# A change to a kernel

A Trainium2 kernel in raw Bass. Each change is traced through the code before it is run; then its result is given, and at the end why.

## The inputs

From the reference program:

~~~python
kernel_name = 'mk_sandwich_d1_jaxref_r8_e04fa8'
_drawn_inputs = setup_inputs
def setup_inputs(seed: int=0):
    np.random.seed(seed)
    _w = jnp.asarray
    def _L0_attn_setup():
        import jax, jax.numpy as jnp
        import numpy as np
        DIM = 256
        HIDDEN = 256
        HEADS = 4
        HD = HIDDEN // HEADS
        EPS = 1e-06
        BATCH = 4
        SEQ = 256
        key = jax.random.key(seed)
        k0, k1, k2, k3 = jax.random.split(key, 4)
        s = 0.02
        x = jax.random.normal(k0, (BATCH, SEQ, DIM), dtype=jnp.float32)
        W_in = jax.random.normal(k1, (HIDDEN, DIM), dtype=jnp.float32) * s
        W_gate = jax.random.normal(k2, (4 * HIDDEN, HIDDEN), dtype=jnp.float32) * s
        b_gate = jnp.zeros((4 * HIDDEN,), dtype=jnp.float32)
        rms_w = jnp.ones((HD,), dtype=jnp.float32)
        W_out = jax.random.normal(k3, (DIM, HIDDEN), dtype=jnp.float32) * s
        return {'x': x, 'W_in': W_in, 'W_gate': W_gate, 'b_gate': b_gate, 'rms_w': rms_w, 'W_out': W_out}
    _L0_attn_in = _L0_attn_setup()
    def _L0_ffn_setup():
        import jax, jax.numpy as jnp
        import numpy as np
        ALPHA = 1.702
        LIMIT = 7.0
        TOP_K = 4
        B, S, H = (1, 128, 256)
        E, D = (16, 256)
        key = jax.random.key(seed)
        ks = jax.random.split(key, 7)
        s = 0.02
        return {'hidden_states': jax.random.normal(ks[0], (B, S, H), dtype=jnp.float32), 'router_weight': jax.random.normal(ks[1], (E, H), dtype=jnp.float32) * s, 'router_bias': jax.random.normal(ks[2], (E,), dtype=jnp.float32) * s, 'gate_up_proj': jax.random.normal(ks[3], (E, H, 2 * D), dtype=jnp.float32) * s, 'gate_up_proj_bias': jax.random.normal(ks[4], (E, 2 * D), dtype=jnp.float32) * s, 'down_proj': jax.random.normal(ks[5], (E, D, H), dtype=jnp.float32) * s, 'down_proj_bias': jax.random.normal(ks[6], (E, H), dtype=jnp.float32) * s}
    _L0_ffn_in = _L0_ffn_setup()
    _d = {'L0_attn_x': _L0_attn_in['x'], 'L0_attn_W_in': _L0_attn_in['W_in'], 'L0_attn_W_gate': _L0_attn_in['W_gate'], 'L0_attn_b_gate': _L0_attn_in['b_gate'], 'L0_attn_rms_w': _L0_attn_in['rms_w'], 'L0_attn_W_out': _L0_attn_in['W_out'], 'L0_ffn_router_weight': _L0_ffn_in['router_weight'], 'L0_ffn_router_bias': _L0_ffn_in['router_bias'], 'L0_ffn_gate_up_proj': _L0_ffn_in['gate_up_proj'], 'L0_ffn_gate_up_proj_bias': _L0_ffn_in['gate_up_proj_bias'], 'L0_ffn_down_proj': _L0_ffn_in['down_proj'], 'L0_ffn_down_proj_bias': _L0_ffn_in['down_proj_bias']}
    _x0 = _d['L0_attn_x']
    _d['L0_attn_x'] = jax.random.normal(jax.random.fold_in(jax.random.key(seed), 1), (16, 256, 256), dtype=_x0.dtype)
    del _x0
    return _d
def setup_inputs(seed=0):
    import zlib
    import numpy as np
    out = dict(_drawn_inputs(seed))
    spreads = {'L0_attn_b_gate': (0.0, 0.1), 'L0_attn_rms_w': (1.0, 0.2)}
    factors = {}
    for name, (base, spread) in spreads.items():
        noise = np.random.default_rng([zlib.crc32(name.encode()), seed]).standard_normal(out[name].shape)
        drawn = base * np.exp(spread * noise) if base else spread * noise
        out[name] = jnp.asarray(drawn.astype(out[name].dtype))
    for name, factor in factors.items():
        out[name] = (out[name] * factor).astype(out[name].dtype)
    return out
~~~

## The kernel

This version passes the check below. Parts that the changes do not touch are left out, as marked.

~~~python
import concourse.bass as bass
from concourse import mybir
from contextlib import ExitStack
import numpy as np
P = 128
BATCH, SEQ, DIM = 16, 256, 256
TOKENS = BATCH * SEQ
HEADS, HD = 4, 64
PAIRS = 2
KT = DIM // P
BLK = 512
BT = BLK // P
NBLK = TOKENS // BLK
NTILE = TOKENS // P
GATES = 4 * DIM
CHUNKS = GATES // P
E, TOPK, FF = 16, 4, 256
ROW = DIM + 2 * E
REGION = TOKENS + P
PAD0 = E * REGION
ZROWS = TOKENS * TOPK
TILES = -(-(ZROWS + E * (P - 1)) // P)
UN = 6
TURNS = -(-TILES // UN)
TILES = TURNS * UN
# ... lines 26 to 31 stand in the diff
LATE = 6
EARLY_SPLIT = 10
X_BITS, A_BITS = 11, 9
PER_TURN = 96
C_IDENT, C_HALF, C_IOTA, C_BASE, C_DEST, C_SEL = 0, 128, 130, 146, 162, 178
C_TILE = C_SEL + 8 * P
# ... lines 38 to 40 left out
C_LEN = C_DUMP + UN
B_TRI, B_ONE, B_PICK = 0, 128, 256
B_LEN = B_PICK + E * P
def constants():
# ... lines 45 to 50 left out
    c[:, C_DEST:C_DEST + BT * TOPK] = (TOPK * (P * np.arange(BT)[None, :, None] + p[:, None, None])
                                       + np.arange(TOPK)).reshape(P, -1)
# ... lines 53 to 59 left out
    c[:, C_PAD + DIM:C_PAD + DIM + E] = 2 * ZROWS
    c[:, C_DUMP:C_DUMP + UN] = ZROWS + P * np.arange(UN) + p[:, None]
# ... lines 62 to 68 left out
class Link:
    def __init__(self, eng, sem):
        self.eng, self.sem, self.n, self.turn = eng, sem, 0, 0
    def __call__(self, ins, apart=False):
        ins.then_inc(self.sem, 1)
        self.n += 1
        self.eng.wait_ge(self.sem, self.n + self.turn)
        if apart:
            self.eng.nop(nofuse=True)
    def send(self, ins):
        ins.then_inc(self.sem, 1)
        self.n += 1
        return self.n + self.turn
    def wait(self, count):
        self.eng.wait_ge(self.sem, count)
    def start(self, i, per):
        self.turn, self.per, self.first = i * per, per, self.n
    def stop(self, turns):
        assert self.n - self.first == self.per, (self.n - self.first, self.per)
        self.n, self.turn = self.first + self.per * turns, 0
def build(nc, x, w_in, w_gate, b_gate, rms_w, w_out, w_router, b_router, w_gu, b_gu, w_dn, b_dn,
# ... lines 90 to 97 left out
    with ctx:
        def sb(name, shape, dt=f32):
            return ctx.enter_context(nc.sbuf_tensor(name, shape, dt))
        def sem(name):
            return ctx.enter_context(nc.semaphore(name))
        routed = nc.dram_tensor("routed", [PAD0 + P, ROW], f32, kind="Internal").ap()
        expert_out = nc.dram_tensor("expert_out", [ZROWS + UN * P, DIM], f32, kind="Internal").ap()
        X = sb("X", [P, NTILE, DIM])
        W = sb("W", [P, (PARTS + 2) * PART])
        K = sb("K", [P, C_LEN])
        KB = sb("KB", [P, B_LEN], bf16)
        Wd = sb("Wd", [P, NTILE, E])
        bias_src = sb("bias_src", [P, 2 * FF])
        bias_gu = sb("bias_gu", [P, 2 * FF], bf16)
        Bdn = sb("Bdn", [E, DIM])
# ... lines 113 to 116 left out
        arena = sb("arena", [P, 12080])
        PS = ctx.enter_context(nc.psum_tensor("PS", [P, 8, 512], f32))
        W16 = W[:, :].bitcast(f16)
        KBf = W[:, 0:B_LEN]
        ident = K[:, C_IDENT:C_IDENT + P]
        triB, oneB = KB[:, B_TRI:B_TRI + P], KB[:, B_ONE:B_ONE + P]
        at = [0]
        def cut(n, parts=P):
            lo = at[0]
            at[0] += n
            assert at[0] <= 12080
            return arena[0:parts, lo:lo + n]
        WcT = cut(KT * GATES).rearrange("p (k g) -> p k g", k=KT)
        WoT = cut(PAIRS * DIM).rearrange("p (k g) -> p k g", k=PAIRS)
        WrT = cut(KT * E).rearrange("p (k g) -> p k g", k=KT)
        xn = cut(BT * DIM).rearrange("p (j d) -> p j d", j=BT)
        xT = cut(KT * BLK).rearrange("p (k t) -> p k t", k=KT)
        stage = at[0]
        g_o = [cut(PAIRS * BLK).rearrange("p (k t) -> p k t", k=PAIRS) for _ in range(2)]
        cell = [cut(PAIRS * BLK).rearrange("p (k t) -> p k t", k=PAIRS) for _ in range(2)]
        WgT = arena[:, stage:stage + KT * GATES].rearrange("p (k g) -> p k g", k=KT)
        WiT = arena[:, stage + KT * GATES:stage + KT * GATES + KT * DIM].rearrange("p (k g) -> p k g", k=KT)
# ... lines 139 to 144 stand in the diff
        at[0] = 0
        xg = [cut(ROW) for _ in range(UN)]
        xh, xl, ah, al = [[cut(DIM // 2).bitcast(f16).rearrange("p (k t) -> p k t", k=KT) for _ in range(2)]
                          for _ in range(4)]
        gate = [cut(FF) for _ in range(2)]
        up = [cut(FF) for _ in range(2)]
        sg = [cut(FF) for _ in range(2)]
        glu = [cut(FF) for _ in range(2)]
        act_ = [cut(FF) for _ in range(2)]
        yb = [cut(DIM) for _ in range(UN)]
        dst = [cut(1).bitcast(u32) for _ in range(UN)]
# ... lines 156 to 168 stand in the diff
            sat[0] += n
            assert sat[0] <= 1024
            v = small[0:parts, lo:lo + n]
            return v if dt == f32 else v.bitcast(dt)
        bG = tiny(CHUNKS)
        rmsw = tiny(1)
        bR = tiny(E)
        mv1 = tiny(NTILE * 2).rearrange("p (j s) -> p j s", s=2)
        r1 = tiny(NTILE)
        nv, na, nb_, ny = tiny(NTILE), tiny(NTILE), tiny(NTILE), tiny(NTILE)
# ... lines 179 to 181 left out
        mr1 = tiny(NTILE)
        rs = tiny(BT + BT * HEADS)
        r2, mr2, mr3 = tiny(BT), tiny(BT), tiny(BT)
# ... lines 185 to 188 left out
        topf = tiny(BT * TOPK).rearrange("p (j s) -> p j s", s=TOPK)
        wexp = tiny(BT * TOPK).rearrange("p (j s) -> p j s", s=TOPK)
        wsum = tiny(BT)
        dest = tiny(BT * TOPK).rearrange("p (j s) -> p j s", s=TOPK)
        slotf = tiny(BT * TOPK).rearrange("p (j s) -> p j s", s=TOPK)
        slot = [tiny(BT * TOPK, i32) for _ in range(2)]
        cnt_col, nt_col, dl_col, end_col = [tiny(1, parts=E) for _ in range(4)]
        cnt_i = tiny(1, i32, parts=E)
        ssq = tiny(PARTS)
        peak, peak_all, expo = tiny(1), tiny(1), tiny(1, i32)
        w_scale = [tiny(1), tiny(1)]
        gu_one, gu_inv, act_scale, y_inv = tiny(1), tiny(1), tiny(1), tiny(1)
        gu_hi, gu_lo = tiny(1), tiny(1)
        oh = sb("oh", [P, BT, TOPK, E])
        prod = sb("prod", [P, BT, TOPK, E])
        slot_e = sb("slot_e", [P, BT, E])
        chosen = sb("chosen", [P, BT, E], bf16)
        before = sb("before", [P, E], bf16)
# ... lines 207 to 212 left out
        scale_ready, high_done, low_done = sem("scale_ready"), sem("high_done"), sem("low_done")
        s_x = [sem(f"s_x{b}") for b in range(2)]
        bias_zero, bias_in, bias_done = sem("bias_zero"), sem("bias_in"), sem("bias_done")
# ... lines 216 to 221 left out
        y_mm, r2_ready, yn_ready = sem("y_mm"), sem("r2_ready"), sem("yn_ready")
        r1_ready, r3_ready = sem("r1_ready"), sem("r3_ready")
        x2_ready, x2T_mm, x2T_ready = sem("x2_ready"), sem("x2T_mm"), sem("x2T_ready")
        log_mm, wdiff, wexp_ready = sem("log_mm"), sem("wdiff"), sem("wexp_ready")
        chosen_ready, rank_mm, before_ready = sem("chosen_ready"), sem("rank_mm"), sem("before_ready")
# ... lines 227 to 233 stand in the diff
        tr_mm, xh_ready, xl_ready, gu_mm = sem("tr_mm"), sem("xh_ready"), sem("xl_ready"), sem("gu_mm")
        gate_ready, sg_ready, act_ready = sem("gate_ready"), sem("sg_ready"), sem("act_ready")
        aT_mm, ah_ready, al_ready, y2_mm = sem("aT_mm"), sem("ah_ready"), sem("al_ready"), sem("y2_mm")
# ... lines 237 to 243 stand in the diff
        rz_ready, yz_ready, yo_ready = sem("rz_ready"), sem("yz_ready"), sem("yo_ready")
        out_sent, ws_ready = sem("out_sent"), sem("ws_ready")
        block = ctx.enter_context(nc.Block())
        x_v = x.rearrange("(n p) d -> p n d", p=P)
        out_v = out.rearrange("(n p) d -> p n d", p=P)
        def steps(eng, step, link=None, per=0):
            step(0, 0), step(1, 1)
            turns = (NBLK - 3) // 2
            with eng.Fori(0, turns) as i:
# ... lines 253 to 258 left out
            for s in range(2 + 2 * turns, NBLK + 2):
                step(s, s)
        def experts(eng, first, n):
            _, values = nc.values_load_multi_w_load_instructions(
                tab_e[0:1, ds(first, n)], engines=[eng], min_val=0, max_val=E - 1,
                skip_runtime_bounds_check_because="the table holds counts, capped at the last expert")
            return values
        def tiles(eng, step, link=None, per=0, name=None):
            def run(first, lo, hi, at, i=None):
                known = experts(name, at, min(hi, TILES) - first) if name else None
                for uj in range(lo, hi):
                    j = uj if i is None else UN * i + uj
                    if name:
                        step(j, uj, i, known[uj - first] if uj - first < len(known) else None,
                             known[uj - 3 - first] if uj - 3 >= first else None)
                    else:
                        step(j, uj, i)
            run(0, 0, UN + 2, 0)
            with eng.Fori(0, TURNS - 2) as i:
                if link:
                    link.start(i, per)
                run(UN - 1, UN + 2, 2 * UN + 2, UN * i + (UN - 1), i)
            if link:
                link.stop(TURNS - 2)
            run(TILES - UN - 1, TILES - UN + 2, TILES + 3, TILES - UN - 1)
        def source(c):
            return W[:, ds((c + 2) * PART, PART)]
        def halves(c, down):
            both = W16[:, ds(c * (2 * PART), 2 * PART)].rearrange("p (e h x) -> p h e x", e=2 if down else 1, h=2)
            return both[:, 0, :, :], both[:, 1, :, :]
        def on(s0, lag):
            return 0 <= s0 - lag < NBLK
        @block.sync
        def _(sp):
# ... lines 293 to 299 stand in the diff
            def load_x(b):
                sp.dma_start(X[:, BT * b:BT * (b + 1), :], x_v[:, BT * b:BT * (b + 1), :]).then_inc(s_x[b % 2], 16)
            sp.dma_start(WiT, w_in).then_inc(s_gate, 16)
            sp.dma_start(WgT, w_gate).then_inc(s_gate, 16)
            load_x(0)
# ... lines 305 to 312 left out
            for b in range(2, NBLK):
# ... lines 314 to 317 left out
            def load_weights(lo, hi, done):
                w, first = (w_gu, 0) if lo < PARTS_GU else (w_dn, PARTS_GU)
                sp.dma_start(W[:, (lo + 2) * PART:(hi + 2) * PART],
                             w[:, (lo - first) * PART:(hi - first) * PART]).then_inc(done, 16)
            for c in range(0, PARTS - LATE, 2):
                load_weights(c, c + 2, s_moe)
            sp.wait_ge(bias_zero, 1)
            for part in range(3):
                sp.dma_start(bias_src[32 * part:32 * part + E, :], b_gu).then_inc(bias_in, 16)
            sp.wait_ge(y_mm, NBLK)
            for c in range(PARTS - LATE, PARTS - 2, 2):
                load_weights(c, c + 2, s_late)
            sp.wait_ge(log_mm, NBLK)
            load_weights(PARTS - 2, PARTS, s_last)
            sp.wait_ge(tab_ready, 1)
            pad = K[:, C_PAD:C_PAD + ROW]
            for e in range(E):
                first = sp.value_load(tab_pad[0:1, e:e + 1], min_val=e * REGION, max_val=e * REGION + TOKENS)
                sp.dma_start(routed[ds(first, P), :], pad).then_inc(pad_sent, 16)
            sp.dma_start(routed[PAD0:PAD0 + P, :], pad).then_inc(pad_sent, 16)
            sp.wait_ge(pad_sent, 16 * (E + 1))
            for b in range(2):
                sp.wait_ge(rows_sent[b], 16 * BT * TOPK * NBLK // 2)
# ... lines 341 to 343 left out
            for u in range(UN):
                load_tile(u, u)
            with sp.Fori(1, TURNS) as i:
                for u in range(UN):
                    sp.wait_ge(tr_mm, UN * i + (u + 1 - UN))
                    sp.wait_ge(dst_ready, UN * i + (u + 1 - UN))
                    load_tile(UN * i + u, u)
            for u in range(UN):
                sp.wait_ge(y_sent[u], 16 * TURNS)
# ... lines 353 to 364 stand in the diff
            mm = nc.tensor.matmul
            pe.wait_ge(s_gate, 16 * 2)
            for n in range(2):
                for m in range(KT):
                    for k in range(KT):
# ... lines 370 to 378 left out
            def gates(t, c, first):
                if c == 0:
                    pe.wait_ge(xT_ready, 2 * t + 2)
                if first or c >= 2:
# ... lines 383 to 407 left out
            def out_product(t):
                pe.wait_ge(h_ready, t + 1)
                for j in range(BT):
                    for q in range(PAIRS):
                        last = mm(PS[:, 4 + j // 2, (j % 2) * DIM:(j % 2 + 1) * DIM], hT[:, q, j * P:(j + 1) * P],
# ... lines 413 to 441 left out
            def step(s, s0, i=None):
                new, mid, old = on(s0, 0), on(s0, 1), on(s0, 2)
                for c in range(CHUNKS):
                    if new:
                        gates(s, c, s0 > 0)
# ... lines 447 to 450 left out
                    if c == 3 and s0 == NBLK:
                        pe.wait_ge(gate_act, 8 * NBLK)
                        peaks(0)
                    if c == 4 and mid:
                        rms_spread(s - 1, s0 > 1)
                    if c == 4 and old:
                        transposes_x2(s - 2, rows[s0 % 2])
# ... lines 458 to 463 left out
                if on(s0, -1):
# ... lines 465 to 471 left out
            pe.wait_ge(before_ready, NBLK + 1)
# ... lines 473 to 481 left out
            pe.wait_ge(bias_done, 1)
            pe.wait_ge(low_done, PARTS + 2)
            def tile_transposes(j, uj, i):
                pe.wait_ge(xg_in[uj % UN], 16 * (uj // UN + 1) if i is None else 16 * i + 16 * (uj // UN + 1))
# ... lines 486 to 537 left out
            def combine(g, b, more=True):
                pe.wait_ge(sT_ready, g + 1)
                pe.wait_ge(yz_ready, g + 1)
# ... lines 541 to 546 left out
                for h in range(2):
                    pe.wait_ge(zz_ready, 2 * g + (h + 1))
                    mm(PS[:, 2 + 2 * b + h, :], ident, zz[h], start=False, stop=True).then_inc(zz_free, 1)
# ... lines 550 to 556 left out
        def _(act):
# ... lines 558 to 567 left out
            def gate_chunk(t, c, s0):
# ... lines 569 to 571 left out
                if c == 6 and s0 >= 2:
                    act.wait_ge(h_ready, t - 1)
                act.wait_ge(gate_mm, 8 * t + (c + 1))
                nc.scalar.activation((g_c, g_i, g_f, g_o[s0 % 2])[kind][:, q, :], PS[:, 2 + c % 2, :],
                                     ACT.Exp if kind == 1 else ACT.Tanh, bias=bG[:, c:c + 1],
                                     scale=1.0 if kind < 2 else 0.5).then_inc(gate_act, 1)
                if c == 5:
                    act.wait_ge(gate_act, 8 * t + 6)
                    copy(g_f, g_f, bias=0.5, scale=0.5).then_inc(f_ready, 1)
            def norm_x(t):
                for j in range(BT):
                    n = ds(BT * t + j, 1)
                    last = nc.scalar.activation(xn[:, j, :], X[:, n, :].rearrange("p n d -> p (n d)"), ACT.Identity,
                                                bias=mr1[:, n], scale=r1[:, n])
                last.then_inc(xn_ready, 1)
            def norm_x1(t, par):
                act.wait_ge(r3_ready, t + 1)
                act.wait_ge(rows_free, t + 1)
                for j in range(BT):
                    last = nc.scalar.activation(rows[par][:, j, 0:DIM],
                                                X[:, ds(BT * t + j, 1), :].rearrange("p n d -> p (n d)"),
                                                ACT.Identity, bias=mr3[:, j:j + 1], scale=rs[:, j:j + 1])
                last.then_inc(x2_ready, 1)
            def square(t, par, later):
# ... lines 596 to 598 left out
                nc.scalar.activation(csq, cell[par], ACT.Square).then_inc(csq_ready, 1)
# ... lines 600 to 602 left out
            def tanh_c(t):
                act.wait_ge(cn_ready, t + 1)
                nc.scalar.activation(cn, cn, ACT.Tanh, scale=rmsw).then_inc(tanh_ready, 1)
            def norm_y(t):
                act.wait_ge(r2_ready, t + 1)
                for j in range(BT):
                    last = nc.scalar.activation(yn[:, j, :], PS[:, 4 + j // 2, (j % 2) * DIM:(j % 2 + 1) * DIM],
                                                ACT.Identity, bias=mr2[:, j:j + 1], scale=r2[:, j:j + 1])
# ... lines 611 to 621 left out
            def high(c, down):
                act.wait_ge(low_done, c + 1)
                hi, lo = halves(c, down)
                nc.scalar.activation(hi, source(c).rearrange("p (e x) -> p e x", e=2 if down else 1), ACT.Copy,
                                     scale=w_scale[down]).then_inc(high_done, 1)
            def step(s, s0, i=None):
                new, mid, old = on(s0, 0), on(s0, 1), on(s0, 2)
                if s0 == NBLK + 1:
                    act.wait_ge(s_late, 16 * (LATE - 2) // 2)
                    for c in range(PARTS - LATE, PARTS - 2):
                        squares(c)
                for c in range(CHUNKS):
                    if c == 1 and mid:
                        square(s - 1, (s0 - 1) % 2, s0 > 1)
                    if new:
                        gate_chunk(s, c, s0)
                    if i is not None and c in (0, 2, 6, 7):
                        if s0 == 2 and c == 0:
                            act.wait_ge(s_moe, 16 * (1 + (PARTS - LATE) // 2))
# ... lines 641 to 643 left out
                    if c == 3 and old:
                        norm_x1(s - 2, s0 % 2)
                    if c == 3 and s0 == NBLK + 1:
                        for part in (4, 5):
                            high(part, 0)
# ... lines 649 to 652 left out
                    if c == 4 and s0 == NBLK + 1:
                        for part in range(6, EARLY_SPLIT):
                            high(part, 0)
                    if c == 5 and on(s0, -1):
                        if s0 == 0:
# ... lines 658 to 661 left out
                if on(s0, -1):
                    evac_x(s + 1)
                if s0 == NBLK:
                    act.wait_ge(scale_ready, 1)
                    for part in range(4):
                        high(part, 0)
                if mid:
                    norm_y(s - 1)
                if s0 == 6:
                    for c in range(PARTS_GU, PARTS - LATE):
                        squares(c)
            act.wait_ge(r1_ready, 1)
            norm_x(0)
# ... lines 675 to 688 stand in the diff
                     scale=float(2 ** X_BITS)).then_inc(xh_ready, 1)
            def tile_step(j, uj, i=None):
                running = i is not None
                if uj == 0:
                    evac_tile(0, 0)
                if running or j + 1 < TILES:
                    evac_tile(j + 1, uj + 1)
                if uj >= 1 and (running or j - 1 < TILES):
                    act.wait_ge(gate_ready, j)
                    nc.scalar.activation(sg[(uj + 1) % 2], gate[(uj + 1) % 2], ACT.Tanh, scale=ALPHA / 2).then_inc(sg_ready, 1)
                if uj >= 2 and (running or j - 2 < TILES):
                    act.wait_ge(aT_mm, j - 1)
                    copy(ah[uj % 2], PS[:, 4 + uj % 2, 0:FF].rearrange("p (k t) -> p k t", k=KT),
                         scale=act_scale).then_inc(ah_ready, 1)
                if uj >= 3:
                    u = (uj - 3) % UN
                    act.wait_ge(dst_ready, j - 2)
                    if uj - 3 >= UN:
                        turn = (uj - 3) // UN
                        act.wait_ge(y_sent[u], 16 * i + 16 * turn if running else 16 * turn)
# ... lines 709 to 716 stand in the diff
            def stage_weights(g, b):
                copy(ws[b], Wd[:, ds(BT * g, BT), :]).then_inc(ws_ready, 1)
# ... lines 719 to 746 stand in the diff
            def wait(s, n):
# ... lines 748 to 754 stand in the diff
                        idx = slot[s0 % 2][:, jk:jk + 1].bitcast(u32)
                        pool.indirect_dma_start(routed, bass.IndirectOffsetOnAxis(ap=idx, axis=0),
                                                rows[s0 % 2][:, jk // TOPK, :], None).then_inc(rows_sent[s0 % 2], 16)
                    n = 16 * BT * TOPK
                    pool.wait_ge(rows_sent[s0 % 2], n * (s0 // 2) if i is None else n * i + n * (s0 // 2))
                    pool.sem_inc(rows_free, 1)
            steps(pool, step)
            pool.wait_ge(tab_ready, 1)
            def tile_step(j, uj, i, e, _):
                running = i is not None
                if uj >= 2 and (running or j - 2 < TILES):
                    u = (uj - 2) % UN
                    wait(y2_ready, j + 1)
                    pool.indirect_dma_start(expert_out, bass.IndirectOffsetOnAxis(ap=dst[u], axis=0),
                                            yb[u], None).then_inc(y_sent[u], 16)
                if running or j < TILES:
                    u = uj % UN
                    turn = uj // UN
                    if turn:
                        wait(y_sent[u], 16 * i + 16 * turn if running else 16 * turn)
                    wait(xg_in[u], 16 * i + (16 + 16 * turn) if running else 16 + 16 * turn)
                    pool.tensor_copy(wraw[u], xg[u][:, ds(e + (DIM + E), 1)])
                    pool.tensor_copy(dstf[u], xg[u][:, ds(e + DIM, 1)]).then_inc(dst_copied, 1)
                    wait(dst_copied, j + 1)
                    pool.tensor_scalar(wgt[u], wraw[u], y_inv, None, ALU.mult)
                    pool.tensor_scalar(dst[u], dstf[u], K[:, C_DUMP + u:C_DUMP + u + 1], None,
                                       ALU.min).then_inc(dst_ready, 1)
            pool.wait_ge(scale_ready, 2)
            tiles(pool, tile_step, name=mybir.EngineType.Pool)
# ... lines 784 to 794 stand in the diff
            L = Link(dve, v_link)
            def newton(w, o, last=None):
                a, b, y, s = na[:, 0:w], nb_[:, 0:w], ny[:, 0:w], nv[:, 0:w]
                L(v.tensor_scalar(a.bitcast(i32), s.bitcast(i32), 1, None, ALU.logical_shift_right))
                L(v.tensor_scalar(y.bitcast(i32), a.bitcast(i32), -1.0, MAGIC, ALU.mult, ALU.add))
                for n in range(3):
                    L(v.tensor_tensor(a, y, y, ALU.mult))
                    L(v.scalar_tensor_tensor(b, a, -0.5, s, ALU.mult, ALU.mult))
                    (last if last and n == 2 else L)(
                        v.scalar_tensor_tensor(y if n < 2 else o, b, 1.5, y, ALU.add, ALU.mult))
            v.memset(bias_src[:, :], 0.0).then_inc(bias_zero, 1)
# ... lines 806 to 814 left out
            def norms_x(lo, hi):
                L(v.tensor_scalar(nv[:, 0:hi - lo], mv1[:, lo:hi, 1], LN_EPS, None, ALU.add))
                newton(hi - lo, r1[:, lo:hi])
                v.scalar_tensor_tensor(mr1[:, lo:hi], mv1[:, lo:hi, 0], -1.0, r1[:, lo:hi], ALU.mult,
                                       ALU.mult).then_inc(r1_ready, 1)
# ... lines 820 to 823 left out
            v.tensor_scalar(bG[:, 4:8], bG[:, 4:8], 0.5, None, ALU.mult).then_inc(half_b, 1)
            dve.wait_ge(s_const, 32)
            v.tensor_copy(KB[:, :], KBf).then_inc(kb_ready, 1)
            L(v.tensor_copy(dest, K[:, C_DEST:C_DEST + BT * TOPK].rearrange("p (j k) -> p j k", k=TOPK)))
            dve.wait_ge(s_x[1], 16)
            stats_x(BT)
            with dve.Fori(1, NBLK // 2) as i:
# ... lines 831 to 835 left out
            L.stop(NBLK // 2 - 1)
            norms_x(BT, NTILE)
            def scan(t, par):
                dve.wait_ge(gate_act, 8 * t + 4)
                L(v.tensor_tensor(g_i, g_i, g_c, ALU.mult))
                dve.wait_ge(f_ready, t + 1)
                for q in range(PAIRS):
                    for b in range(BLK // SEQ):
                        w = slice(b * SEQ, (b + 1) * SEQ)
                        last = v.tensor_tensor_scan(cell[par][:, q, w], g_f[:, q, w], g_i[:, q, w], 0.0,
                                                    ALU.mult, ALU.add)
                last.then_inc(cell_ready, 1)
            def stats(src, mv, eps):
# ... lines 849 to 855 left out
                L(v.tensor_scalar(nv[:, 0:BT], mv[:, :, 1], eps, None, ALU.add))
            def residual(t):
                Xb = X[:, ds(BT * t, BT), :]
                dve.wait_ge(yn_ready, t + 1)
                L(v.tensor_tensor(Xb, Xb, yn, ALU.add))
                stats(lambda j: X[:, ds(BT * t + j, 1), :].rearrange("p n d -> p (n d)"), mv3, LN_EPS)
            def block_norms(t, mid, old):
                if not old:
                    L(v.memset(nv[:, 0:BT], 1.0))
                if mid:
                    dve.wait_ge(ms_mm, t + 1)
                    L(v.tensor_scalar(nv[:, BT:BT + BT * HEADS], PS[:, 6, 0:BT * HEADS], 1.0 / HD, RMS_EPS,
                                      ALU.mult, ALU.add))
# ... lines 869 to 874 left out
                if old:
                    v.scalar_tensor_tensor(mr3, mv3[:, :, 0], -1.0, rs[:, 0:BT], ALU.mult, ALU.mult).then_inc(r3_ready, 1)
            def y_stats(t):
                dve.wait_ge(y_mm, t + 1)
                stats(lambda j: PS[:, 4 + j // 2, (j % 2) * DIM:(j % 2 + 1) * DIM], mv2, 4 * LN_EPS)
            def y_norm(done=r2_ready):
                a, b, y, x = na[:, 0:BT], nb_[:, 0:BT], ny[:, 0:BT], nv[:, 0:BT]
                n = L.send(v.tensor_scalar(a.bitcast(i32), x.bitcast(i32), 1, None, ALU.logical_shift_right))
                yield
                L.wait(n)
                n = L.send(v.tensor_scalar(y.bitcast(i32), a.bitcast(i32), -1.0, MAGIC, ALU.mult, ALU.add))
                for turn in range(3):
                    yield
                    L.wait(n)
                    n = L.send(v.tensor_tensor(a, y, y, ALU.mult))
                    yield
                    L.wait(n)
                    n = L.send(v.scalar_tensor_tensor(b, a, -0.5, x, ALU.mult, ALU.mult))
                    yield
                    L.wait(n)
                    n = L.send(v.scalar_tensor_tensor(r2 if turn == 2 else y, b, 1.5, y, ALU.add, ALU.mult))
                yield
                L.wait(n)
                v.scalar_tensor_tensor(mr2, mv2[:, :, 0], -1.0, r2, ALU.mult, ALU.mult).then_inc(done, 1)
            def scale_cell(t, par):
                dve.wait_ge(rb_mm, t + 1)
                v.tensor_tensor(cn, cell[par], PS[:, 4:6, :], ALU.mult).then_inc(cn_ready, 1)
            def hidden(t, par):
                dve.wait_ge(tanh_ready, t + 1)
                v.scalar_tensor_tensor(hT, g_o[par], 1.0, cn, ALU.add, ALU.mult).then_inc(h_ready, 1)
            JK = [P, BT, TOPK, E]
            def choose(t, par):
# ... lines 907 to 915 left out
                v.tensor_tensor(wexp, top[:, :, 0:TOPK], top[:, :, 0:1].to_broadcast([P, BT, TOPK]),
                                ALU.subtract).then_inc(wdiff, 1)
# ... lines 918 to 920 left out
                with nc.allow_low_precision("counts up to four are exact in bfloat16"):
                    v.tensor_reduce(chosen[:, :, :], oh[:, :, :, :].rearrange("p j k e -> p j e k"), AX,
                                    ALU.add).then_inc(chosen_ready, 1)
            def row_tails(t, par):
# ... lines 925 to 932 left out
                m = L.send(v.tensor_reduce(wsum, wexp, AX, ALU.add))
                yield
                L.wait(m)
                total(rows[par][:, :, DIM:DIM + E])
                m = L.send(v.reciprocal(wsum, wsum))
                yield
                L.wait(m)
                L.send(v.tensor_scalar(dest, dest, float(TOPK * BLK), None, ALU.add))
                n = L.send(v.tensor_tensor(wexp, wexp, wsum.unsqueeze(2).to_broadcast([P, BT, TOPK]), ALU.mult))
                yield
                L.wait(n)
                n = product(wexp)
                yield
                L.wait(n)
                n = total(Wb)
                yield
                L.wait(n)
                n = L.send(v.tensor_scalar(rows[par][:, :, DIM + E:ROW], Wb, 0.5, None, ALU.mult))
                yield
                L.wait(n)
            def slots(t, par):
                dve.wait_ge(rank_mm, t + 1)
                L(v.tensor_tensor(slot_e[:, :, :], PS[:, 7, 256:256 + BT * E].rearrange("p (j e) -> p j e", e=E),
                                  K[:, C_BASE:C_BASE + E].unsqueeze(1).to_broadcast([P, BT, E]), ALU.add))
                L(v.tensor_tensor(prod[:, :, :, :], oh[:, :, :, :],
                                  slot_e[:, :, :].unsqueeze(2).to_broadcast(JK), ALU.mult))
                L(v.tensor_reduce(slotf, prod[:, :, :, :], AX, ALU.add))
                v.tensor_copy(slot[par].rearrange("p (j k) -> p j k", k=TOPK), slotf).then_inc(slot_ready, 1)
                L(v.tensor_reduce(mstep[:, :], chosen[:, :, :].rearrange("p j e -> p e j"), AX, ALU.add))
                v.tensor_tensor(before[:, :], before[:, :], mstep[:, :], ALU.add).then_inc(before_ready, 1)
# ... lines 963 to 968 left out
            def scales(which):
                lo, hi = ((0, PARTS_GU), (PARTS_GU, PARTS))[which]
# ... lines 971 to 976 left out
                L(v.tensor_scalar(expo, expo, 1, None, ALU.add))
                L(v.tensor_scalar(expo, expo, 1, None, ALU.logical_shift_right))
                def power(o, sign, exponent):
                    return v.tensor_scalar(o.bitcast(i32), expo, sign * 2.0 ** 23, exponent * 2.0 ** 23, ALU.mult, ALU.add)
                if which == 0:
# ... lines 982 to 984 left out
                    L(power(gu_one, -1, 205 + X_BITS))
                    v.tensor_scalar(gu_lo, gu_one, -LIMIT, None, ALU.mult)
                    L(v.tensor_scalar(gu_hi, gu_one, LIMIT, None, ALU.mult))
# ... lines 988 to 990 left out
                dve.sem_inc(scale_ready, 1)
            def low(c, down):
                dve.wait_ge(high_done, c + 1)
                dve.nop(nofuse=True)
                hi, lo = halves(c, down)
                v.scalar_tensor_tensor(lo, source(c).rearrange("p (e x) -> p e x", e=2 if down else 1), w_scale[down],
                                       hi, ALU.mult, ALU.subtract).then_inc(low_done, 1)
            def step(s, s0, i=None):
                mid, old = on(s0, 1), on(s0, 2)
                pm, po = (s0 - 1) % 2, s0 % 2
# ... lines 1001 to 1006 left out
                if s0 == NBLK:
                    scales(0)
                if s0 == NBLK + 1:
                    for c in range(2, EARLY_SPLIT):
                        low(c, 0)
# ... lines 1012 to 1016 left out
                if s0 == NBLK:
                    for c in range(2):
                        low(c, 0)
# ... lines 1020 to 1026 left out
            L(v.tensor_tensor(tab_pad[:, :], PS[0:1, 0, 0:E], K[0:1, C_BASE:C_BASE + E], ALU.add))
            L(v.tensor_scalar(cnt_i, PS[0:E, 1, 0:1], float(P - 1), None, ALU.add))
            L(v.tensor_scalar(cnt_i, cnt_i, 7, None, ALU.logical_shift_right))
            L(v.tensor_copy(nt_col, cnt_i))
            v.tensor_scalar(dl_col, nt_col, -float(P), float(REGION), ALU.mult, ALU.add).then_inc(nt_ready, 1)
            dve.wait_ge(end_mm, 1)
            L(v.tensor_copy(end_col, PS[0:E, 2, 0:1]))
            v.tensor_scalar(ended, K[0:E, C_TILE:C_TILE + TILES], end_col, None, ALU.is_ge).then_inc(cmp_ready, 1)
            dve.wait_ge(tab_mm, 1)
            L(v.scalar_tensor_tensor(rowf, K[0:1, C_TILE:C_TILE + TILES], float(P), PS[0:1, 4, 0:TILES],
# ... lines 1037 to 1057 stand in the diff
                                       float(2 ** X_BITS), xh[uj % 2], ALU.mult, ALU.subtract).then_inc(xl_ready, 1)
            def a_low(j, uj):
                dve.wait_ge(ah_ready, j + 1)
                v.scalar_tensor_tensor(al[uj % 2], PS[:, 4 + uj % 2, 0:FF].rearrange("p (k t) -> p k t", k=KT),
                                       act_scale, ah[uj % 2], ALU.mult, ALU.subtract).then_inc(al_ready, 1)
            def tile_step(j, uj, i=None):
# ... lines 1064 to 1068 left out
                if running or j < TILES:
                    dve.wait_ge(gu_mm, j + 1)
                    v.tensor_scalar(gate[b], PS[:, 2 + b, 0:FF], gu_inv, LIMIT, ALU.mult, ALU.min).then_inc(gate_ready, 1)
                    L.send(v.tensor_scalar(up[b], PS[:, 2 + b, FF:2 * FF], gu_hi, gu_lo, ALU.min, ALU.max))
                if running or j + 2 < TILES:
                    x_low(j + 2, uj + 2)
                if running or j < TILES:
                    dve.wait_ge(sg_ready, j + 1)
                    L(v.scalar_tensor_tensor(glu[b], sg[b], 1.0, gate[b], ALU.add, ALU.mult))
                    v.scalar_tensor_tensor(act_[b], up[b], gu_one, glu[b], ALU.add, ALU.mult).then_inc(act_ready, 1)
# ... lines 1079 to 1089 stand in the diff
            def add_z(g, b):
                Xb = X[:, ds(BT * g, BT), :]
                dve.wait_ge(yz_ready, g + 3)
                v.tensor_tensor(Xb, Xb, yz[b], ALU.add).then_inc(yo_ready, 1)
            def group(g, b, first=False, last=False):
# ... lines 1095 to 1101 stand in the diff
                dve.wait_ge(zz_free, 2 * g + 4)
# ... lines 1103 to 1109 stand in the diff
                group(2 * i + 1, 1)
                group(2 * i + 2, 0)
            L.stop(NBLK // 2 - 1)
            group(NBLK - 1, 1, last=True)
            add_z(NBLK - 1, 1)
def kernel(**inputs):
# ... lines 1116 to 1121 left out
    wg = a["L0_attn_W_gate"].reshape(PAIRS, 2, 4, HD, DIM)[:, :, order].transpose(2, 0, 1, 3, 4).reshape(GATES, DIM)
    bg = a["L0_attn_b_gate"].reshape(PAIRS, 2, 4, HD)[:, :, order].transpose(2, 0, 1, 3).reshape(CHUNKS, P)
    gu = a["L0_ffn_gate_up_proj"].reshape(E, KT, P, FF, 2).transpose(2, 0, 1, 4, 3)
    dn = a["L0_ffn_down_proj"].reshape(E, KT, P, DIM).transpose(2, 0, 1, 3)
    cst, cstb = constants()
    arrays = {
        "x": np.ascontiguousarray(a["L0_attn_x"].reshape(TOKENS, DIM)),
# ... lines 1129 to 1136 left out
        "b_gu": np.ascontiguousarray(a["L0_ffn_gate_up_proj_bias"].reshape(E, FF, 2).transpose(0, 2, 1)).reshape(E, 2 * FF),
# ... lines 1138 to 1145 left out
    out = nc.dram_tensor("out", [TOKENS, DIM], f32, kind="ExternalOutput").ap()
    build(nc, *args, out)
    r = run_bass_kernel_spmd(nc, [arrays], core_ids=[0])
    return r.results[0]["out"].reshape(BATCH, SEQ, DIM)
~~~

## The check

Each version is built for the chip and then run in the instruction-level simulator with its race detector on. The run must end, and the outputs must be finite and agree with the reference within bounds. A version can fail by a data race, a semaphore race, a deadlock, NaN or inf, wrong values, a read of memory that it has not written, or a refusal by the build. The simulator fills memory that was never written with NaN and refuses most reads of bytes that still belong to an earlier tile.

## Change 1, to the kernel above

~~~diff
--- before.py
+++ after.py
@@ -26,6 +26,7 @@
 LIMIT, ALPHA = 7.0, 1.702
 LN_EPS, RMS_EPS = 1e-5, 1e-6
 MAGIC = float(0x5F3759DF)
+ZIN = 8
 PART = 1024
 PARTS_GU, PARTS_DN = E * KT * 2 * FF // PART, E * KT * DIM // PART
 PARTS = PARTS_GU + PARTS_DN
@@ -139,6 +140,7 @@
         g_i, g_c, csq, g_f, cn, hT, yn, x2T = [
             W[:, n * PART:(n + 1) * PART].rearrange("p (k t) -> p k t", k=k)
             for n, k in zip((0, 1, *range(PARTS + 2 - LATE, PARTS + 2)), (PAIRS,) * 6 + (BT, KT))]
+        spread_bias = arena[:, stage + 2 * PART:stage + 3 * PART]
         junk = cut(PART // 2).bitcast(bf16)
         spread = [cut(P) for _ in range(2)]
         rows = [cut(BT * ROW).rearrange("p (j d) -> p j d", j=BT) for _ in range(2)]
@@ -156,13 +158,13 @@
         dstf = [cut(1) for _ in range(UN)]
         wgt = [cut(1) for _ in range(UN)]
         wraw = [cut(1) for _ in range(UN)]
-        at[0] = 0
-        zin = [cut(TOPK * DIM).rearrange("p (k d) -> p k d", k=TOPK) for _ in range(4)]
-        zs = [cut(4 * DIM).rearrange("p (u k d) -> p u k d", u=2, k=2) for _ in range(2)]
         zz = [cut(2 * DIM).rearrange("p (u d) -> p u d", u=2) for _ in range(2)]
         sT = [cut(BT * P, E) for _ in range(2)]
         ws = [cut(BT * E).rearrange("p (j e) -> p j e", j=BT) for _ in range(2)]
         yz = [cut(BT * DIM).rearrange("p (j d) -> p j d", j=BT) for _ in range(2)]
+        zin = [W[:, n * PART:(n + 1) * PART].rearrange("p (k d) -> p k d", k=TOPK) for n in range(ZIN)]
+        zs = [W[:, n * PART:(n + 1) * PART].rearrange("p (u k d) -> p u k d", u=2, k=2)
+              for n in range(ZIN, ZIN + ZIN // 2)]
         sat = [0]
         def tiny(n, dt=f32, parts=P):
             lo = sat[0]
@@ -227,7 +229,7 @@
         slot_ready = sem("slot_ready")
         rows_sent = [sem(f"rows_sent{b}") for b in range(2)]
         rows_free = sem("rows_free")
-        v_link = sem("v_link")
+        v_link, p_link = sem("v_link"), sem("p_link")
         cnt_mm, nt_ready, end_mm, cmp_ready = sem("cnt_mm"), sem("nt_ready"), sem("end_mm"), sem("cmp_ready")
         tab_mm, tab_ready, pad_sent = sem("tab_mm"), sem("tab_ready"), sem("pad_sent")
         xg_in = [sem(f"xg_in{u}") for u in range(UN)]
@@ -237,7 +239,7 @@
         y2_ready = sem("y2_ready")
         dst_copied, dst_ready = sem("dst_copied"), sem("dst_ready")
         y_sent = [sem(f"y_sent{u}") for u in range(UN)]
-        z_in = [sem(f"z_in{u}") for u in range(4)]
+        z_in = [sem(f"z_in{u}") for u in range(ZIN)]
         zs_ready, zs_free = sem("zs_ready"), sem("zs_free")
         zz_ready, zz_free = sem("zz_ready"), sem("zz_free")
         sT_mm, sT_ready = sem("sT_mm"), sem("sT_ready")
@@ -293,7 +295,7 @@
             sp.sem_inc(rows_free, 2)
             sp.sem_inc(low_done, 2)
             sp.sem_inc(squared, 1)
-            sp.sem_inc(zs_free, 2)
+            sp.sem_inc(zs_free, ZIN // 2)
             sp.sem_inc(zz_free, 2)
             sp.sem_inc(y2_ready, 2)
             sp.sem_inc(yz_ready, 2)
@@ -353,12 +355,12 @@
             z_v = expert_out[0:ZROWS, :].rearrange("(n p k) d -> n p k d", p=P, k=TOPK)
             def load_z(n, u):
                 sp.dma_start(zin[u], z_v[ds(n, 1), :, :, :].rearrange("n p k d -> (n p) k d")).then_inc(z_in[u], 16)
-            for u in range(4):
+            for u in range(ZIN):
                 load_z(u, u)
-            with sp.Fori(1, NTILE // 4) as i:
-                for u in range(4):
-                    sp.wait_ge(zs_ready, 4 * i + (u + 1 - 4))
-                    load_z(4 * i + u, u)
+            with sp.Fori(1, NTILE // ZIN) as i:
+                for u in range(ZIN):
+                    sp.wait_ge(zs_ready, ZIN * i + (u + 1 - ZIN))
+                    load_z(ZIN * i + u, u)
             sp.wait_ge(out_sent, 16 * NBLK)
         @block.tensor
         def _(pe):
@@ -675,14 +677,16 @@
             evac_x(0)
             act.wait_ge(half_b, 1)
             steps(act, step)
-            with act.Fori(EARLY_SPLIT, PARTS_GU) as i:
-                high(i, 0)
             act.wait_ge(s_last, 16)
             for c in range(PARTS - 2, PARTS):
                 squares(c)
+            with act.Fori(0, (PARTS_GU - EARLY_SPLIT) // 2) as i:
+                for n in range(EARLY_SPLIT, EARLY_SPLIT + 2):
+                    high(2 * i + n, 0)
             act.wait_ge(scale_ready, 2)
-            with act.Fori(PARTS_GU, PARTS) as i:
-                high(i, 1)
+            with act.Fori(0, PARTS_DN // 2) as i:
+                for n in range(PARTS_GU, PARTS_GU + 2):
+                    high(2 * i + n, 1)
             def evac_tile(j, uj):
                 act.wait_ge(tr_mm, j + 1)
                 copy(xh[uj % 2], PS[:, uj % 2, 0:DIM].rearrange("p (k t) -> p k t", k=KT),
@@ -709,8 +713,6 @@
                     act.wait_ge(y2_mm, j - 2)
                     copy(yb[u], PS[:, 6 + (uj + 1) % 2, 0:DIM], scale=wgt[u]).then_inc(y2_ready, 1)
             tiles(act, tile_step)
-            for u in range(UN):
-                act.wait_ge(y_sent[u], 16 * TURNS)
             def store(g):
                 act.wait_ge(yo_ready, g + 1)
                 act.dma_start(out_v[:, ds(BT * g, BT), :], X[:, ds(BT * g, BT), :]).then_inc(out_sent, 16)
@@ -719,28 +721,23 @@
             def evac_weights(g, b):
                 act.wait_ge(sT_mm, g + 1)
                 copy(sT[b], PS[0:E, b, :]).then_inc(sT_ready, 1)
-            def group(g, b, first=False, ahead=2):
-                if ahead > 0:
-                    evac_weights(g + 1, 1 - b)
-                if ahead > 1:
+            for g in range(2):
+                stage_weights(g, g)
+            for g in range(NBLK + 2):
+                b = g % 2
+                if g < NBLK:
+                    evac_weights(g, b)
+                if g + 2 < NBLK:
                     stage_weights(g + 2, b)
-                act.wait_ge(rz_ready, g + 1)
-                for u in range(BT):
-                    last = nc.scalar.activation(yz[b][:, u, :], PS[:, 2 + 2 * b + u // 2, (u % 2) * DIM:(u % 2 + 1) * DIM],
-                                                ACT.Identity, bias=mr2[:, u:u + 1], scale=r2[:, u:u + 1])
-                last.then_inc(yz_ready, 1)
-                if not first:
-                    store(g - 1)
-            stage_weights(0, 0)
-            stage_weights(1, 1)
-            evac_weights(0, 0)
-            group(0, 0, True)
-            group(1, 1)
-            with act.Fori(1, NBLK // 2 - 1) as i:
-                group(2 * i, 0)
-                group(2 * i + 1, 1)
-            group(NBLK - 2, 0, ahead=1)
-            group(NBLK - 1, 1, ahead=0)
+                if g >= 2:
+                    act.wait_ge(rz_ready, g - 1)
+                    for u in range(BT):
+                        last = nc.scalar.activation(
+                            yz[b][:, u, :], PS[:, 2 + 2 * b + u // 2, (u % 2) * DIM:(u % 2 + 1) * DIM],
+                            ACT.Identity, bias=mr2[:, u:u + 1], scale=r2[:, u:u + 1])
+                    last.then_inc(yz_ready, 1)
+                if g >= 3:
+                    store(g - 3)
             store(NBLK - 1)
         @block.gpsimd
         def _(pool):
@@ -748,7 +745,21 @@
                 pool.wait_ge(s, n)
                 if not isinstance(n, int):
                     pool.nop(nofuse=True)
+            def bias_parts():
+                C = Link(pool, p_link)
+                rest, mid_part = spread_bias[:, 0:2 * FF], spread_bias[:, 2 * FF:3 * FF].bitcast(bf16)
+                pool.wait_ge(scale_ready, 1)
+                pool.wait_ge(bias_in, 48)
+                C(pool.tensor_scalar(bias_src[:, :], bias_src[:, :], gu_one, None, ALU.mult))
+                C(pool.tensor_copy(bias_gu[:, :], bias_src[:, :]))
+                C(pool.tensor_tensor(rest, bias_src[:, :], bias_gu[:, :], ALU.subtract))
+                C(pool.tensor_copy(bias_gu[32:64, :], rest[32:64, :]))
+                C(pool.tensor_copy(mid_part, rest))
+                C(pool.tensor_tensor(rest, rest, mid_part, ALU.subtract))
+                pool.tensor_copy(bias_gu[64:96, :], rest[64:96, :]).then_inc(bias_done, 1)
             def step(s, s0, i=None):
+                if s0 == NBLK:
+                    bias_parts()
                 if on(s0, 2):
                     wait(slot_ready, s - 1)
                     for jk in range(BT * TOPK):
@@ -784,11 +795,11 @@
             def pair_sums(n, u, i):
                 wait(z_in[u], 16 * i + 16)
                 if u % 2 == 0:
-                    wait(zs_free, 2 * i + (u // 2 + 1))
+                    wait(zs_free, (ZIN // 2) * i + (u // 2 + 1))
                 pool.tensor_tensor(zs[u // 2][:, u % 2], zin[u][:, 0:2, :], zin[u][:, 2:4, :], ALU.add).then_inc(zs_ready, 1)
-            with pool.Fori(0, NTILE // 4) as i:
-                for u in range(4):
-                    pair_sums(4 * i + u, u, i)
+            with pool.Fori(0, NTILE // ZIN) as i:
+                for u in range(ZIN):
+                    pair_sums(ZIN * i + u, u, i)
         @block.vector
         def _(dve):
             v = nc.vector
@@ -1037,21 +1048,13 @@
                                      ALU.mult, ALU.add))
             L(v.tensor_scalar(tab_row[:, :], rowf, float(PAD0), None, ALU.min))
             v.tensor_scalar(tab_e[:, :], PS[0:1, 3, 0:TILES], float(E - 1), None, ALU.min).then_inc(tab_ready, 1)
-            with dve.Fori(EARLY_SPLIT, PARTS_GU) as i:
-                low(i, 0)
-            rest = cell[0][:, 0, :]
-            mid_part = cell[0][:, 1, 0:FF].bitcast(bf16)
-            dve.wait_ge(bias_in, 48)
-            L(v.tensor_scalar(bias_src[:, :], bias_src[:, :], gu_one, None, ALU.mult))
-            L(v.tensor_copy(bias_gu[:, :], bias_src[:, :]))
-            L(v.tensor_tensor(rest, bias_src[:, :], bias_gu[:, :], ALU.subtract))
-            L(v.tensor_copy(bias_gu[32:64, :], rest[32:64, :]))
-            L(v.tensor_copy(mid_part, rest))
-            L(v.tensor_tensor(rest, rest, mid_part, ALU.subtract))
-            v.tensor_copy(bias_gu[64:96, :], rest[64:96, :]).then_inc(bias_done, 1)
+            with dve.Fori(0, (PARTS_GU - EARLY_SPLIT) // 2) as i:
+                for n in range(EARLY_SPLIT, EARLY_SPLIT + 2):
+                    low(2 * i + n, 0)
             scales(1)
-            with dve.Fori(PARTS_GU, PARTS) as i:
-                low(i, 1)
+            with dve.Fori(0, PARTS_DN // 2) as i:
+                for n in range(PARTS_GU, PARTS_GU + 2):
+                    low(2 * i + n, 1)
             def x_low(j, uj):
                 dve.wait_ge(xh_ready, j + 1)
                 v.scalar_tensor_tensor(xl[uj % 2], PS[:, uj % 2, 0:DIM].rearrange("p (k t) -> p k t", k=KT),
@@ -1079,11 +1082,11 @@
                 if uj >= 1 and (running or j - 1 < TILES):
                     a_low(j - 1, uj - 1)
             tiles(dve, tile_step, L, 2 * UN)
-            def sum_pairs(g, h):
+            def sum_pairs(g, b, h):
                 dve.wait_ge(zs_ready, BT * g + (2 * h + 2))
                 dve.nop(nofuse=True)
                 dve.wait_ge(zz_free, 2 * g + (h + 1))
-                n = L.send(v.tensor_tensor(zz[h], zs[h][:, :, 0, :], zs[h][:, :, 1, :], ALU.add))
+                n = L.send(v.tensor_tensor(zz[h], zs[2 * b + h][:, :, 0, :], zs[2 * b + h][:, :, 1, :], ALU.add))
                 L.wait(n)
                 dve.sem_inc(zs_free, 1)
                 dve.sem_inc(zz_ready, 1)
@@ -1095,7 +1098,7 @@
                 def rest():
                     if not last:
                         for h in range(2):
-                            sum_pairs(g + 1, h)
+                            sum_pairs(g + 1, 1 - b, h)
                             yield
                     if not first:
                         add_z(g - 1, 1 - b)
@@ -1103,7 +1106,7 @@
                 stats(lambda j: PS[:, 2 + 2 * b + j // 2, (j % 2) * DIM:(j % 2 + 1) * DIM], mv2, LN_EPS)
                 alternate(y_norm(rz_ready), rest())
             for h in range(2):
-                sum_pairs(0, h)
+                sum_pairs(0, 0, h)
             group(0, 0, first=True)
             with dve.Fori(0, NBLK // 2 - 1) as i:
                 L.start(i, 32)
~~~

### Trace

1. The hunks, in order.
- `ZIN = 8` is new. `spread_bias` is a new view of `arena`.
- `zin` (8) and `zs` (4) move into `W`. `zz`, `sT`, `ws` and `yz` now follow `wraw` in `arena`.
- `p_link` is new, `z_in` has 8 entries, and the initial `zs_free` is 4.
- SP loads z tiles eight deep.
- ACT runs the last `squares` before the high splits of parts 10..15. The split loops take two parts per trip.
- ACT drops its `y_sent` waits after `tiles(act, tile_step)`, and its final phase becomes a static loop over `g`.
- Pool gains `bias_parts` at `s0 == NBLK`. `pair_sums` runs eight per trip.
- DVE loses the bias code, gets paired `low` loops, and `sum_pairs` indexes `zs[2 * b + h]`.

2. Arena layout. WcT 2048 + WoT 512 + WrT 32 + xn 1024 + xT 1024 gives `stage` = 4640. `g_o` ends at 6688, `cell[0]` is 6688..7712, and `cell[1]` ends at 8736. `spread_bias` starts at 4640 + 2048 = 6688, which is exactly `cell[0]`. `rest` is its first 512 words. `mid_part` is 256 words, or 512 bf16 elements. Shapes match `bias_src`.

3. Is `cell[0]` free when Pool writes it? Pool waits `scale_ready` >= 1, which DVE raises in `scales(0)` at s0 = 8. Block 6 is the last user of `cell[0]`. Its `scale_cell` waits `rb_mm`, which follows ACT's square, and `hidden(6)` feeds `norm_y(6)` at step 7. At step 8 mid is block 7, in `cell[1]`, and step 9 has no mid. The DVE `step` body is partly left out, but the printed parities put block 6 before `scales(0)`. `L(power(gu_one, ...))` completes before the increment, so the scalar is written.

4. Pool chain. `C(...)` increments `p_link` and waits for it after every producer, so no cross-core staleness arises. The final `tensor_copy` raises `bias_done`. All operands are SBUF, and the partition starts are 0, 32 and 64. A `[P,1]` scalar in a Pool `tensor_scalar` already appears with `y_inv`. PE waits `bias_done` before any tile.

5. Can Pool blocking at step 8 starve anyone? Pool has finished scatters 0..5, and `rows_free` is 2 + 6 = 8. `norm_x1(6)` needs 7 and `norm_x1(7)` needs 8. `scales(0)` depends on squares, PE peaks and the part loads, none of which names Pool in the printed lines. `bias_in` is issued by SP before its `y_mm` wait. No cycle forms.

6. Expert-phase overlap. xg 1728, the f16 buffers 1024, the ten 256-word buffers 2560, yb 1536, and dst/dstf/wgt/wraw 24 end at 6872. So `yb[5]` and the small columns share bytes with the bias scratch. `yb` writes follow `y2_mm`, hence `bias_done`. The columns are written by Pool later in its own stream.
`zz` ends at 7896, `sT` at 8920, `ws` at 9048 and `yz` at 11096, below 12080. None touches `yb`, so these writes do not need the removed ACT waits on `y_sent`. `ws` overlaps `junk`, whose printed user is ACT's square work. `yz` overlaps `rows`, and their scatters were awaited before SP loaded any tile.

7. `W` has 26 blocks. `zin` takes blocks 0..7 and `zs` 8..11, where the gate/up halves live. Could a load overwrite weights still being read? SP waits `y_sent[u] >= 16 * TURNS` for all six u before `load_z`. Each send follows `y2_ready`, `y2_mm` and that tile's gate/up matmuls. Pool writes `zs` only after `z_in`. The same SP waits put every `expert_out` write before the reads.

8. z ring. For i = 1, u = 0, SP waits `zs_ready` 1, and tile 0 is summed. For i = 3, u = 7 it waits 24, and tile 23 is summed. Each `z_in[u]` has one DMA in flight, with Pool waits of 16..64 over four trips.
`zs_free` starts at 4. Trip 0 waits 1..4, and trip 1 u = 0 waits 5, which is the free after group 0, h = 0. Tile n uses `zs[(n % 8) // 2]`. DVE reads `zs[2 * b + h]` with b = g % 2, called as `sum_pairs(g + 1, 1 - b, h)`. Tile 4 goes to `zs[2]`, and group 1, h = 0 reads `zs[2]`. The last group is 7, b = 1, for tiles 28..31 in slots 2 and 3.

9. Split loops. (16 - 10) / 2 = 3 trips cover 10..15, and four trips cover 16..23. `high(c)` waits `low_done` c + 1 with an initial 2, hence `low(c - 2)`, whose source is block c. `low(c)` waits `high_done` c + 1. The order is unchanged.

10. Moving `squares(22)` and `squares(23)` ahead of high. They read blocks 24 and 25 after `s_last`, which the splits do not write. But before, high(12) waited for low(10), after DVE's table reads, so PE's second peak matmul was held behind them. Now `squared` can rise earlier. Does that matmul hit a bank DVE still reads, such as bank 3 for `tab_e`? The body and bank of `peaks` and PE lines 473 to 481 are left out. Bank 2's last table read precedes `cmp_ready`; bank 3 or 4 would need another wait. This stays open, and no printed line shows a fault.

11. ACT final loop. At g it evacuates sT(g), stages g + 2, normalises g - 2 and stores g - 3. Iteration 9 normalises 7 and stores 6, and then `store(7)` runs. There are eight stages and eight evacuations. Restaging `ws[b]` follows `sT_mm >= g + 1`, so that transpose has read it. Overwriting `sT[b]` needs combine(g - 2) complete. The transpose placement in PE is left out. Transposing one ahead in combine, or two ahead at its end, puts transpose g after combine(g - 2), and matmuls complete in order.

12. Deadlock there? combine(g) needs `yz_ready` g + 1, with an initial 2, so norm(g - 2), done in iteration g. DVE group g needs norm(g - 1) in iteration g + 1, behind `sT_mm` g + 2. Either placement supplies that transpose by the end of combine(g). `sum_pairs(g + 1)` is issued before `add_z(g - 1)`. At `store(g - 3)`, DVE group g - 2 has added it. No loop closes.

13. Are `r2` and `mr2` overwritten while ACT lags? In group g + 1, `add_z(g)` waits `yz_ready` g + 3, so norm(g) is complete. It is at most the third part of `rest()`, while `r2` is written at the last turn of `y_norm`. `yz[b]` is rewritten after `rz_ready` of group g, which follows `add_z(g - 2)` in group g - 1.

14. Earlier PE entry into the final phase. Banks 0/1 were read before `xh_ready` and `xl_ready`, 2/3 before `act_ready`, and 4/5 before `ah_ready` and `al_ready`. PE had to have each of these for its last tile.

15. No printed line yields a failure. The riskiest new access is z data over the gate/up weights, closed by `sp.wait_ge(y_sent[u], 16 * TURNS)`. The remaining doubt is the second peak matmul's bank against the table reads, which would be a data race. The forecast is a pass.

Verdict before the run: it passes the check (chance of passing: 75 in 100).

### Result

The version failed with a data race.

~~~text
RaceCondition: Serialization hazard (Pool instruction with Q7 core 0 reading SBUF partitions 64-79 then Pool instruction with Q7 core 4 reading SBUF partitions 64-79): the earlier instruction is Pool instruction #108 and engine Pool is only synchronized with Pool instructions through #107 when the current instruction issues; two Q7 cores both reading, or both writing, the same 16 SBUF partitions at the same time can corrupt data and hang the Pool engine (seen on trn2 hardware). Make the Pool engine wait for the earlier instruction's completion before it issues the current one.
Earlier instruction:
I-4359 :  PL TensorCopy wait:S[p_link]>=6 out=[dt.bfloat16@bias_gu_set+32768:[[512, 32], [1, 512]]] in=[dt.float32@arena_set+779808:[[12080, 32], [1, 512]]]  update:S[bias_done]++1
Current instruction:
I-4363 :  PL DMACopy out=[dt.float32@routed_set:[[288, 67712], [1, 288]]] in=[dt.float32@arena_set+9504:[[12080, 128], [1, 288]], dt.uint32@small_set+677:[[1024, 128], [1, 1]], R[Pool_last_index_4361]] queue=qPoolDynamic mode=Copy oob_is_err=True cce_op=AluOpType.bypass single_packet=False ant_dge_precooked=False  update:S[rows_sent0]+=16
~~~

## Trying a fix

The message pairs Pool instruction #108, the copy into `bias_gu[64:96, :]`, with the scatter from `rows[0]`. Its input offset 779808 is 64 * 12080 + 6688: `rest` at partition 64. Q7 cores are counted from an operand's start partition, so core 0 reads partitions 64-79 there, while core 4 reads them for the 128-partition scatter. The copy's wait on `p_link` >= 6 covers only #107. Its own completion raises `bias_done`, which PE awaits and Pool does not. Change 1 moved this unwaited last copy onto Pool, in front of block 6's scatters. Pool must wait for #108 before going on. `bias_done` already marks that completion and has no other printed increment, so a wait at the end of `bias_parts` suffices. The copy starting at partition 32 is already awaited through `C`; the other printed Pool compute operands start at partition 0.

~~~diff
--- before.py
+++ after.py
@@ -758,4 +758,5 @@
                 C(pool.tensor_tensor(rest, rest, mid_part, ALU.subtract))
                 pool.tensor_copy(bias_gu[64:96, :], rest[64:96, :]).then_inc(bias_done, 1)
+                pool.wait_ge(bias_done, 1)
             def step(s, s0, i=None):
                 if s0 == NBLK:
~~~

The added wait completes #108 before any scatter of block 6 issues, so no two Q7 cores can read partitions 64-79 together. The awaited copy depends only on Pool's own finished chain, so no cycle is added, and the single increment keeps PE's wait valid. No space or count changes. The first race may have hidden a later one, chiefly the second peak matmul's PSUM bank against DVE's table reads, in left-out lines. A pass is still more likely. Chance of passing: 82 in 100.

The patched version passed the check.

The run confirms that `pool.wait_ge(bias_done, 1)` removes the reported hazard and that no other fault was hidden behind it in the simulator; the patched version was not run on a chip. The patch cures the fault. It gives up only the overlap of the last bias copy with the Pool work that follows, and keeps all of change 1. The second peak matmul's order against the table reads rests on left-out lines.

## Why change 1 failed

The deciding rule comes from the message: two Q7 cores may not both read, or both write, the same 16 partitions unless Pool has waited for the earlier instruction. The Trainium skill's GPSIMD page supplies the premise that consecutive Pool instructions are no barrier between cores. Before the change these lines ran on `dve`, so Pool had no operand that started off partition 0. A chip is exposed too, since the hazard is real on trn2; no chip was run, so whether the two overlap in a given run is not shown.

The trace in hindsight. Step 4 went wrong. It said "`C(...)` increments `p_link` and waits for it after every producer", yet named the exception next: "The final `tensor_copy` raises `bias_done`". It considered only stale reads inside the chain, and did not ask whether Pool itself waits for the last copy. Step 5 reached the point where Pool goes on to its scatters, but asked only about starvation.

Step 6 omitted overlaps. `zz` (6872 to 7896) also shares bytes with the bias scratch, which runs from 6688 to 7456. `junk` begins at 8736, so `sT[1]` (8408 to 8920) meets it as well as `ws`, and `yz` meets `junk`, `spread` and `rows`. It also called the square work `junk`'s "printed user", though no printed line uses `junk`. These slips do not bear on this failure. Its remark that the small columns are "written by Pool later in its own stream" repeats step 4's mistake: stream order alone does not hold those writes behind the last copy's reads of the same bytes by other cores.

Step 15 said that "No printed line yields a failure", which is false: the last `pool.tensor_copy` and the scatters after it are printed, and no Pool wait for that copy stands between them. Step 10 left open a race between the second peak matmul and the table reads. The patched version keeps that order and the simulator reported nothing there; the chip is not run.

To carry over. When work moves to Pool with operands whose start partitions differ from those of the Pool instructions around them, work out which Q7 core serves each group of 16 partitions. Where a later Pool instruction uses a different core on the same 16 partitions and both cores read, or both write, them, Pool needs a wait for the earlier instruction's completion or an explicit drain before it issues the later one, the last of a chain and a following scatter included. A semaphore that only another engine awaits does not order Pool's own cores, unless Pool then waits for something that engine does after its wait.
